# Attention rebuilt around DVE block transposes: two key halves with a rescaled merge, V staged through a DRAM tile, and a new step schedule

A Trainium2 kernel in Tile, reviewed for correctness before it was run.

## The reference

~~~python
import numpy as np
import jax
import jax.numpy as jnp
def _softmax(x, axis=-1):
    return jax.nn.softmax(x, axis=axis)
def _gelu(x):
    return jax.nn.gelu(x, approximate=True)
def _silu(x):
    return jax.nn.silu(x)
def _sigmoid(x):
    return jax.nn.sigmoid(x)
def _layernorm(x, axis=-1, eps=1e-05):
    m = jnp.mean(x, axis=axis, keepdims=True)
    v = jnp.var(x, axis=axis, keepdims=True)
    return (x - m) / jnp.sqrt(v + eps)
def _scatter_add(tgt, idx, src, axis=0):
    return tgt.at[idx].add(src)
def _segment_sum(src, seg, n):
    return jax.ops.segment_sum(src, seg, n)
kernel_name = 'mk_seq_postln_d1_jaxref_r4_a7640d'
def setup_inputs(seed: int=0):
    np.random.seed(seed)
    _w = jnp.asarray
    def _L0_attn_setup():
        import jax, jax.numpy as jnp
        import numpy as np
        B, S, D, H = (2, 512, 512, 16)
        HD = D // H
        key = jax.random.key(seed)
        kx, kq, kk, kv, ko = jax.random.split(key, 5)
        scale = 1.0 / np.sqrt(D)
        return {'x': jax.random.normal(kx, (B, S, D), dtype=jnp.float32), 'wq': jax.random.normal(kq, (D, D), dtype=jnp.float32) * scale, 'wk': jax.random.normal(kk, (D, D), dtype=jnp.float32) * scale, 'wv': jax.random.normal(kv, (D, D), dtype=jnp.float32) * scale, 'wo': jax.random.normal(ko, (D, D), dtype=jnp.float32) * scale}
    _L0_attn_in = _L0_attn_setup()
    def _L0_ffn_setup():
        import jax, jax.numpy as jnp
        import numpy as np
        RANK = 64
        SCALING = 1.0 / RANK
        TEMPERATURE = 1.0
        key = jax.random.key(seed)
        k_x, k_a, k_b, k_w = jax.random.split(key, 4)
        B_, S, D = (4, 512, 512)
        E, R, O = (8, RANK, 512)
        x = jax.random.normal(k_x, (B_, S, D), dtype=jnp.float32)
        A = jax.random.normal(k_a, (E, R, D), dtype=jnp.float32) * (1.0 / np.sqrt(D))
        Bw = jax.random.normal(k_b, (E, O, R), dtype=jnp.float32) * 0.02
        Wr = jax.random.normal(k_w, (E, D), dtype=jnp.float32) * (1.0 / np.sqrt(D))
        br = jnp.zeros((E,), dtype=jnp.float32)
        return {'x': x, 'A': A, 'B': Bw, 'Wr': Wr, 'br': br}
    _L0_ffn_in = _L0_ffn_setup()
    _d = {'L0_attn_x': _L0_attn_in['x'], 'L0_attn_wq': _L0_attn_in['wq'], 'L0_attn_wk': _L0_attn_in['wk'], 'L0_attn_wv': _L0_attn_in['wv'], 'L0_attn_wo': _L0_attn_in['wo'], 'L0_ffn_A': _L0_ffn_in['A'], 'L0_ffn_B': _L0_ffn_in['B'], 'L0_ffn_Wr': _L0_ffn_in['Wr'], 'L0_ffn_br': _L0_ffn_in['br']}
    _x0 = _d['L0_attn_x']
    _d['L0_attn_x'] = jax.random.normal(jax.random.fold_in(jax.random.key(seed), 1), (4, 1024, 512), dtype=_x0.dtype)
    del _x0
    return _d
def reference(L0_attn_x, L0_attn_wq, L0_attn_wk, L0_attn_wv, L0_attn_wo, L0_ffn_A, L0_ffn_B, L0_ffn_Wr, L0_ffn_br):
    def _L0_attn_ref(x, wq, wk, wv, wo):
        import jax, jax.numpy as jnp
        import numpy as np
        B, S, D, H = (2, 512, 512, 16)
        HD = D // H
        bsz, seqlen, dim = x.shape
        xq = (x @ wq.T).reshape(bsz, seqlen, H, HD)
        xk = (x @ wk.T).reshape(bsz, seqlen, H, HD)
        xv = (x @ wv.T).reshape(bsz, seqlen, H, HD)
        scores = jnp.einsum('bqhd,bkhd->bhqk', xq, xk)
        probs = jax.nn.softmax(scores.astype(jnp.float32), axis=-1).astype(xq.dtype)
        out = jnp.einsum('bhqk,bkhd->bqhd', probs, xv).reshape(bsz, seqlen, dim)
        return out @ wo.T
    def _L0_ffn_ref(x, A, B, Wr, br):
        import jax, jax.numpy as jnp
        import numpy as np
        RANK = 64
        SCALING = 1.0 / RANK
        TEMPERATURE = 1.0
        batch, seq, d = x.shape
        E, out_dim = (B.shape[0], B.shape[1])
        x_flat = x.reshape(-1, d)
        logits = (x_flat @ Wr.T + br) / TEMPERATURE
        probs = jax.nn.softmax(logits, axis=-1)
        expert_idx = jnp.argmax(probs, axis=-1)
        expert_weight = jnp.max(probs, axis=-1)
        h = jnp.einsum('nd,erd->ner', x_flat, A)
        y = jnp.einsum('ner,eor->neo', h, B) * SCALING
        sel = jnp.take_along_axis(y, expert_idx[:, None, None], axis=1)[:, 0, :]
        out_flat = sel * expert_weight[:, None]
        return out_flat.reshape(batch, seq, out_dim)
    x = L0_attn_x
    x = _layernorm(x + _L0_attn_ref(x, L0_attn_wq, L0_attn_wk, L0_attn_wv, L0_attn_wo), axis=-1)
    x = _layernorm(x + _L0_ffn_ref(x, L0_ffn_A, L0_ffn_B, L0_ffn_Wr, L0_ffn_br), axis=-1)
    return x
_drawn_inputs = setup_inputs
def setup_inputs(seed=0):
    import zlib
    import numpy as np
    out = dict(_drawn_inputs(seed))
    spreads = {'L0_ffn_br': (0.0, 0.8)}
    factors = {'L0_ffn_A': 8.0, 'L0_ffn_B': 8.0, 'L0_ffn_Wr': 8.0}
    for name, (base, spread) in spreads.items():
        noise = np.random.default_rng([zlib.crc32(name.encode()), seed]).standard_normal(out[name].shape)
        drawn = base * np.exp(spread * noise) if base else spread * noise
        out[name] = jnp.asarray(drawn.astype(out[name].dtype))
    for name, factor in factors.items():
        out[name] = (out[name] * factor).astype(out[name].dtype)
    return out
~~~

## The kernel before

This version passed the check below.

~~~python
from contextlib import ExitStack
import concourse.bass as bass
import concourse.tile as tile
from concourse import mybir
from concourse.bass import ts
from concourse.masks import make_identity
from concourse._compat import with_exitstack
F32 = mybir.dt.float32
BF16 = mybir.dt.bfloat16
AF = mybir.ActivationFunctionType
ALU = mybir.AluOpType
AX = mybir.AxisListType
PSUM = bass.MemoryType.PSUM
P = 128
HD = 32
GH = P // HD
QC = 256
NP = 3
EPS = 1e-5
def keep_order(tc):
    last = {}
    for i in list(tc.nc.cur_bb.bb.instructions):
        if i.engine in last:
            tc.add_manual_dep(
                i,
                last[i.engine].name,
                mybir.DependencyInfo(mybir.DependencyClass.NoSync, mybir.DependencyReason.DATA),
                reason="program order",
            )
        last[i.engine] = i
@with_exitstack
def attention_then_experts(
    ctx: ExitStack,
    tc: tile.TileContext,
    x: bass.AP,
    xt: bass.AP,
    wq: bass.AP,
    wk: bass.AP,
    wv: bass.AP,
    wo: bass.AP,
    wa: bass.AP,
    wb: bass.AP,
    wr: bass.AP,
    br: bass.AP,
    out: bass.AP,
    rank: int,
):
    nc = tc.nc
    pe, act, dve, pool, sync = nc.tensor, nc.scalar, nc.vector, nc.gpsimd, nc.sync
    B, S, D = x.shape
    E = wr.shape[1]
    C = D // P
    NK = S // P
    NQ = S // QC
    TQ = QC // P
    NS = 2 * NK
    HT = NK // 2
    assert E * rank == D and P % rank == 0 and NS == NQ * NK // 2
    scaling = 1.0 / rank
    const = ctx.enter_context(tc.tile_pool(name="const", bufs=1))
    work = ctx.enter_context(tc.tile_pool(name="work", bufs=2))
    psum = ctx.enter_context(tc.tile_pool(name="psum", bufs=1, space=PSUM))
    banks = [psum.tile([P, 512], F32, tag=f"bank{i}", name=f"bank{i}") for i in range(8)]
    turn_of = [0]
    def bank():
        turn_of[0] += 1
        return banks[(turn_of[0] - 1) % len(banks)]
    def weight(name, src):
        w = const.tile([P, C, src.shape[1]], F32, tag=name, name=name)
        return w, lambda eng: eng.dma_start(w, src.rearrange("(c p) o -> p c o", p=P))
    def load_xt(b, n):
        t = work.tile([P, C, QC], F32, tag="xT", name="xT", bufs=3)
        sync.dma_start(t, xt[b].rearrange("(c p) s -> p c s", p=P)[:, :, ts(n, QC)])
        return t
    wq_sb, load_wq = weight("wq", wq)
    wk_sb, load_wk = weight("wk", wk)
    wv_sb, load_wv = weight("wv", wv)
    wo_sb, load_wo = weight("wo", wo)
    wr_sb, load_wr = weight("wr", wr)
    wa_sb, load_wa = weight("wa", wa)
    wb_sb, load_wb = weight("wb", wb)
    load_wq(sync)
    load_wk(act)
    ident = const.tile([P, P], F32, tag="ident", name="ident")
    make_identity(nc, ident)
    ident_b = const.tile([P, P], BF16, tag="ident_b", name="ident_b")
    pool.tensor_copy(ident_b, ident)
    ones_b = const.tile([P, P], BF16, tag="ones_b", name="ones_b")
    pool.memset(ones_b, 1.0)
    ones = const.tile([P, HD], F32, tag="ones", name="ones")
    pool.memset(ones, 1.0)
    power = const.tile([P, TQ], F32, tag="power", name="power")
    pool.memset(power, -0.5)
    rev = const.tile([P, TQ, E], F32, tag="rev", name="rev")
    for e in range(E):
        pool.memset(rev[:, :, e], float(E - e))
    expand_f = work.tile([NP * E, D], F32, tag="both", name="expand_f")
    pool.memset(expand_f, 0.0)
    for i in range(NP):
        pool.affine_select(
            out=expand_f.rearrange("p (e r) -> p e r", r=rank),
            in_=expand_f.rearrange("p (e r) -> p e r", r=rank),
            compare_op=ALU.not_equal,
            fill=1.0,
            base=-i * E,
            pattern=[[-1, E], [0, rank]],
            channel_multiplier=1,
        )
    expand = const.tile([NP * E, D], BF16, tag="expand", name="expand")
    pool.tensor_copy(expand, expand_f)
    spread_m = [const.tile([P, HT, GH, HD], BF16, tag=f"sm{i}", name=f"sm{i}") for i in range(2)]
    for t in spread_m:
        pool.memset(t, 0.0)
    load_wv(nc.gpsimd)
    load_wo(nc.gpsimd)
    load_wr(nc.gpsimd)
    load_wa(nc.gpsimd)
    load_wb(nc.gpsimd)
    br_sb = const.tile([P, E], F32, tag="br", name="br_sb")
    nc.gpsimd.dma_start(br_sb, br.to_broadcast((P, E)))
    def split(n, parts, name):
        pool.tensor_copy(parts[0], n)
        r = n
        for i in range(1, NP):
            rest = work.tile(list(n.shape), F32, tag=name, name=name, bufs=4)
            pool.tensor_tensor(rest, r, parts[i - 1], ALU.subtract)
            pool.tensor_copy(parts[i], rest)
            r = rest
    units = [(b, g) for b in range(B) for g in range(C)]
    qk, vS, mT, aT, top, probs, dens = {}, {}, {}, {}, {}, {}, {}
    def project_qk(u, n):
        b, g = units[u]
        s = {}
        def load():
            s["x"] = load_xt(b, n)
        def run():
            if n == 0:
                qk[u] = work.tile([P, 2, S], F32, tag="qk", name="qk", bufs=3)
            ps = bank()
            for i, w in enumerate((wq_sb, wk_sb)):
                for c in range(C):
                    pe.matmul(
                        ps[:, ts(i, QC)], w[:, c, ts(g, P)], s["x"][:, c, :], start=(c == 0), stop=(c == C - 1)
                    )
            act.copy(qk[u][:, :, ts(n, QC)], ps.rearrange("p (i q) -> p i q", q=QC))
        return load, run
    def project_v(b, n):
        s = {}
        def load():
            s["x"] = load_xt(b, n)
        def row(t):
            def f():
                if n == 0 and t == 0:
                    vS[b] = [work.tile([P, NK, D // 2], F32, tag="v", name="v", bufs=3) for _ in range(2)]
                ps = bank()
                for c in range(C):
                    pe.matmul(ps, s["x"][:, c, ts(t, P)], wv_sb[:, c, :], start=(c == 0), stop=(c == C - 1))
                for i in range(2):
                    act.copy(vS[b][i][:, n * TQ + t, :], ps[:, ts(i, D // 2)])
            return f
        return [(load if t == 0 else None, row(t)) for t in range(TQ)]
    def scores(u, s):
        t, n = divmod(s, 2)
        if s == 0:
            top[u] = work.tile([P, NK, GH, 2], F32, tag="top", name="top")
        tiles = [bank() for _ in range(GH)]
        for j, ps in enumerate(tiles):
            r = slice(j * HD, (j + 1) * HD)
            pe.matmul(ps, qk[u][r, 0, ts(t, P)], qk[u][r, 1, ts(n, 512)], start=True, stop=True)
        for j, ps in enumerate(tiles):
            dve.tensor_reduce(top[u][:, t, j, n : n + 1], ps, axis=AX.X, op=ALU.max, negate=True)
        if s % (NS // 2) == NS // 2 - 1:
            h = s // (NS // 2)
            m = work.tile([P, HT, GH], F32, tag="m", name="m")
            parts = [spread_m[h][:, :, :, i] for i in range(NP)]
            dve.tensor_reduce(m, top[u][:, ts(h, HT), :, :], axis=AX.X, op=ALU.min)
            split(m, parts, "mrest")
    def turn_m(u, h):
        ps = bank()
        for t in range(HT):
            pe.matmul(
                ps[:, ts(t, P)], spread_m[h][:, t, :, :].rearrange("p j i -> p (j i)"), ident_b, start=True, stop=True
            )
        mT[u, h] = work.tile([P, HT * P], BF16, tag="mT", name="mT", bufs=3)
        act.copy(mT[u, h], ps)
    def weigh(u, s):
        c, kp = divmod(s, NK // 2)
        h, off = divmod(c * QC, HT * P)
        tiles = [bank() for _ in range(GH)]
        rows = [slice(j * HD, (j + 1) * HD) for j in range(GH)]
        for j, ps in enumerate(tiles):
            r = slice(j * HD, j * HD + NP)
            pe.matmul(
                ps.rearrange("p (k q) -> p k q", q=QC),
                ones_b[r, :],
                mT[u, h][r, off : off + QC].unsqueeze(1).to_broadcast((NP, 2, QC)),
                start=True,
                stop=False,
            )
        for k in range(2):
            for r, ps in zip(rows, tiles):
                pe.matmul(
                    ps[:, ts(k, QC)],
                    qk[u][r, 1, ts(2 * kp + k, P)],
                    qk[u][r, 0, ts(c, QC)],
                    start=False,
                    stop=(k == 1),
                )
        pr = work.tile([P, 2, GH, QC], F32, tag="probs", name="probs", bufs=5)
        probs[u, c, kp] = pr
        for j, ps in enumerate(tiles):
            act.activation(pr[:, :, j, :], ps.rearrange("p (k q) -> p k q", q=QC), AF.Exp)
        if kp == 0:
            dens[u, c] = work.tile([P, GH * QC], F32, tag="dens", name="dens")
            pool.tensor_add(
                dens[u, c],
                pr[:, 0].rearrange("p j q -> p (j q)"),
                pr[:, 1].rearrange("p j q -> p (j q)"),
            )
        else:
            for k in range(2):
                pool.tensor_add(dens[u, c], dens[u, c], pr[:, k].rearrange("p j q -> p (j q)"))
    def combine(u, c):
        b, g = units[u]
        ps = bank()
        v = vS[b][g // 2]
        for k in range(NK):
            for j in range(GH):
                col = (g % 2) * P + j * HD
                pe.matmul(
                    ps[j * HD : (j + 1) * HD, 0:QC],
                    v[:, k, col : col + HD],
                    probs[u, c, k // 2][:, k % 2, j, :],
                    start=(k == 0),
                    stop=(k == NK - 1),
                )
        for j in range(GH):
            pe.matmul(
                ps[j * HD : (j + 1) * HD, QC : 2 * QC], ones, dens[u, c][:, ts(j, QC)], start=True, stop=True
            )
        both = work.tile([P, 2 * QC], F32, tag="both", name="both")
        act.copy(both, ps)
        dve.reciprocal(both[:, QC:], both[:, QC:])
        aT[b, g, c] = work.tile([P, QC], F32, tag="aT", name="aT", bufs=17)
        dve.tensor_mul(aT[b, g, c], both[:, :QC], both[:, QC:])
    def after(b, n, late=False):
        s = {"h": {}}
        every = (P, TQ, E)
        def load():
            for t in range(TQ):
                s["h"][t] = work.tile([P, D], F32, tag="h", name="h", bufs=6)
                sync.dma_start(s["h"][t], x[b, ts(n * TQ + t, P), :])
        def stats(t):
            if t == 0:
                s["mv"] = work.tile([P, TQ, 2], F32, tag="mv", name="mv")
            st = work.tile([P, 6], F32, tag="st", name="st")
            dve.bn_stats(st, s["h"][t])
            dve.bn_aggr(s["mv"][:, t, :], st)
            if t == TQ - 1:
                var = work.tile([P, TQ], F32, tag="var", name="var")
                pool.tensor_scalar_add(var, s["mv"][:, :, 1], EPS)
                s["rstd"] = work.tile([P, TQ], F32, tag="rstd", name="rstd")
                pool.tensor_tensor(s["rstd"], var, power, ALU.pow)
        def norm():
            for t in range(TQ):
                dve.tensor_scalar(
                    s["h"][t], s["h"][t], s["mv"][:, t, 0:1], s["rstd"][:, t : t + 1], ALU.subtract, ALU.mult
                )
        def project(t):
            def f():
                ps = bank()
                for c in range(C):
                    pe.matmul(ps, aT[b, c, n][:, ts(t, P)], wo_sb[:, c, :], start=(c == 0), stop=(c == C - 1))
                dve.tensor_add(s["h"][t], ps, s["h"][t])
                stats(t)
            return f
        def turn():
            if late:
                room = work.tile([P, 2, GH, QC], F32, tag="probs", name="room", bufs=5)
                s["hT"], s["u"] = room[:, 0], room[:, 1]
            else:
                s["hT"] = work.tile([P, C, QC], F32, tag="hT", name="hT", bufs=1)
            for t in range(TQ):
                ps = bank()
                for c in range(C):
                    pe.transpose(ps[:, ts(c, P)], s["h"][t][:, ts(c, P)], ident)
                act.copy(s["hT"][:, :, ts(t, P)], ps.rearrange("p (c q) -> p c q", q=P))
        def logits():
            ps = bank()[:, : TQ * E].rearrange("p (t e) -> p t e", e=E)
            for t in range(TQ):
                for c in range(C):
                    pe.matmul(
                        ps[:, t, :], s["hT"][:, c, ts(t, P)], wr_sb[:, c, :], start=(c == 0), stop=(c == C - 1)
                    )
            lg = s["lg"] = work.tile([P, TQ, E], F32, tag="lg", name="lg")
            dve.tensor_add(lg, ps, br_sb.unsqueeze(1).to_broadcast(every))
            best = work.tile([P, TQ], F32, tag="best", name="best")
            dve.tensor_reduce(best, lg, axis=AX.X, op=ALU.max)
            dve.tensor_sub(lg, lg, best.unsqueeze(2).to_broadcast(every))
            s["ex"] = work.tile([P, TQ, E], F32, tag="ex", name="ex")
            act.activation(s["ex"], lg, AF.Exp)
        def gate():
            lg = s["lg"]
            den = work.tile([P, TQ], F32, tag="den", name="den")
            dve.tensor_reduce(den, s["ex"], axis=AX.X, op=ALU.add)
            gt = work.tile([P, TQ], F32, tag="gate", name="gate")
            dve.reciprocal(gt, den)
            dve.tensor_scalar_mul(gt, gt, scaling)
            pick = work.tile([P, TQ, E], F32, tag="pick", name="pick")
            dve.tensor_scalar(pick, lg, 0.0, None, ALU.is_equal)
            dve.tensor_mul(pick, pick, rev)
            first = work.tile([P, TQ], F32, tag="first", name="first")
            dve.tensor_reduce(first, pick, axis=AX.X, op=ALU.max)
            dve.tensor_tensor(pick, pick, first.unsqueeze(2).to_broadcast(every), ALU.is_equal)
            dve.tensor_mul(pick, pick, gt.unsqueeze(2).to_broadcast(every))
            s["g3"] = work.tile([P, TQ, NP, E], BF16, tag="g3", name="g3")
            parts = [s["g3"][:, :, i, :] for i in range(NP)]
            split(pick, parts, "grest")
        def turn_gate():
            ps = bank()
            for t in range(TQ):
                pe.matmul(
                    ps[: NP * E, ts(t, P)],
                    s["g3"][:, t, :, :].rearrange("p i e -> p (i e)"),
                    ident_b,
                    start=True,
                    stop=True,
                )
            s["gT"] = work.tile([NP * E, QC], BF16, tag="gT", name="gT")
            act.copy(s["gT"], ps[: NP * E, :QC])
        def up(k2):
            def f():
                if k2 == 0 and not late:
                    s["u"] = work.tile([P, C, QC], F32, tag="u", name="u", bufs=1)
                u = s["u"][:, ts(k2, 2), :]
                pg, ps = bank(), bank()
                for i in range(2):
                    pe.matmul(pg[:, ts(i, QC)], expand[:, ts(2 * k2 + i, P)], s["gT"], start=True, stop=True)
                act.copy(u, pg.rearrange("p (i q) -> p i q", q=QC))
                for i in range(2):
                    for c in range(C):
                        pe.matmul(
                            ps[:, ts(i, QC)],
                            wa_sb[:, c, ts(2 * k2 + i, P)],
                            s["hT"][:, c, :],
                            start=(c == 0),
                            stop=(c == C - 1),
                        )
                dve.tensor_mul(u, ps.rearrange("p (i q) -> p i q", q=QC), u)
            return f
        def down(t):
            def f():
                ps = bank()
                for k in range(C):
                    pe.matmul(ps, s["u"][:, k, ts(t, P)], wb_sb[:, k, :], start=(k == 0), stop=(k == C - 1))
                dve.tensor_add(s["h"][t], ps, s["h"][t])
                stats(t)
            return f
        def store():
            norm()
            for t in range(TQ):
                sync.dma_start(out[b, ts(n * TQ + t, P), :], s["h"][t])
        first = [project(t) for t in range(TQ)]
        light = [norm, turn, logits, gate, turn_gate]
        second = [up(k) for k in range(C // 2)] + [down(t) for t in range(TQ)]
        return load, first, light, second, store
    steps = [(u, s) for u in range(-1, len(units)) for s in range(NS)]
    fill = {at: [] for at in range(len(steps) + NS)}
    small = {at: [] for at in range(len(steps) + 8 * NS)}
    early = {at: [] for at in range(len(steps) + NS)}
    def at(u, s):
        return (u + 1) * NS + s
    def put(where, load, run):
        fill[where].append(run)
        if load:
            early[max(where - 2, 0)].append(load)
    free = {u: [] for u in range(-1, len(units) + 1)}
    for u in range(-1, len(units)):
        slots = list(range(NS))
        if u >= 0:
            for c in range(NQ):
                where = at(u, (c + 1) * (NS // NQ))
                fill.setdefault(where, []).append(lambda u=u, c=c: combine(u, c))
            slots = [s for s in slots if s % (NS // NQ)]
        if u == -1:
            others = [p for n in range(NQ) for p in project_v(0, n)]
            others += [project_qk(1, n) for n in range(NQ)]
            for i, (load, run) in enumerate(others):
                put(at(-1, (i * NS) // len(others)), load, run)
            continue
        b, g = units[u]
        for n in range(NQ):
            if u + 2 < len(units):
                put(at(u, 4 * n + 1), *project_qk(u + 2, n))
        slots = [s for s in slots if s % 4 != 1]
        if g >= C // 2 and b + 1 < B:
            vs = [p for n in range(NQ) for p in project_v(b + 1, n)]
            mine = vs[(g - C // 2) * NK // 2 : (g - C // 2 + 1) * NK // 2]
            for i, p in enumerate(mine):
                put(at(u, 4 * i + 2), *p)
            slots = [s for s in slots if s % 4 != 2]
        free[u] = slots
    def pipeline(blocks):
        order = list(blocks[0][1])
        for i, blk in enumerate(blocks):
            if i + 1 < len(blocks):
                order += blocks[i + 1][1]
            order += blk[3]
        return order
    def place(blocks, places, delays):
        order = pipeline(blocks)
        seat = {}
        for where, run in zip(places, order):
            fill.setdefault(where, []).append(run)
            seat[id(run)] = where
        before = 0
        for load, first, light, second, store in blocks:
            early.setdefault(max(seat[id(first[0])] - 3, 0), []).append(load)
            w = max(seat[id(first[-1])], before) + 1
            before = seat[id(second[C // 2 - 1])]
            for i, f in enumerate(light):
                small.setdefault(w + delays[i], []).append(f)
            assert w + delays[-1] <= seat[id(second[0])], "too near"
            small.setdefault(seat[id(second[-1])] + 1, []).append(store)
    for b in range(1, B):
        places = [at(u, s) for u in range(b * C, (b + 1) * C) for s in free[u]]
        place([after(b - 1, n) for n in range(NQ)], places, (0, 1, 2, 3, 5))
    for n in range(NQ):
        load, run = project_qk(0, n)
        load()
        run()
    for i, (u, s) in enumerate(steps):
        for f in early.get(i, []):
            f()
        if u >= 0:
            weigh(u, s)
        if u + 1 < len(units):
            scores(u + 1, s)
        for h in range(2):
            if u + 1 < len(units) and s == h * (NS // 2) + NS // 2 - 1:
                small.setdefault(i + 3, []).insert(0, lambda u=u, h=h: turn_m(u + 1, h))
        for f in small.get(i, []):
            f()
        for f in fill.get(i, []):
            f()
    for f in small.get(len(steps), []) + fill.get(len(steps), []):
        f()
    blocks = [after(B - 1, n, late=True) for n in range(NQ)]
    order, loads = [], {0: [0, 1]}
    for n, part in ((0, 1), (1, 1), (2, 1), (0, 3), (1, 3), (3, 1), (2, 3), (3, 3)):
        if (n, part) in ((1, 1), (1, 3)):
            loads[len(order) + part // 2 * 2] = [n + 1 + part // 2]
        order += [(n, f) for f in blocks[n][part]]
    waiting = {}
    for i, (n, f) in enumerate(order):
        for k in loads.get(i, []):
            blocks[k][0]()
        if f is blocks[n][3][0]:
            for g in waiting.pop(n, []):
                g()
        f()
        for k in list(waiting):
            waiting[k].pop(0)()
            if not waiting[k]:
                del waiting[k]
        if f is blocks[n][1][-1]:
            waiting[n] = blocks[n][2][:-1] + [lambda: None, blocks[n][2][-1]]
        if f is blocks[n][3][-1]:
            waiting[n] = [blocks[n][4]]
    for g in sum(waiting.values(), []):
        g()
    keep_order(tc)
def kernel(
    L0_attn_x, L0_attn_wq, L0_attn_wk, L0_attn_wv, L0_attn_wo, L0_ffn_A, L0_ffn_B, L0_ffn_Wr, L0_ffn_br
):
    import numpy as np
    import concourse.bacc as bacc
    from concourse.bass_utils import run_bass_kernel_spmd
    x, A, Bw, br = (np.asarray(a) for a in (L0_attn_x, L0_ffn_A, L0_ffn_B, L0_ffn_br))
    E, R, D = A.shape
    layouts = {
        "x": x,
        "xt": x.transpose(0, 2, 1),
        "wq": np.asarray(L0_attn_wq).T,
        "wk": np.asarray(L0_attn_wk).T,
        "wv": np.asarray(L0_attn_wv).T,
        "wo": np.asarray(L0_attn_wo).T,
        "wa": A.reshape(E * R, D).T,
        "wb": Bw.transpose(0, 2, 1).reshape(E * R, -1),
        "wr": np.asarray(L0_ffn_Wr).T,
        "br": br.reshape(1, E),
    }
    nc = bacc.Bacc("TRN2", target_bir_lowering=False, num_devices=1)
    arrays, args = {}, []
    for name, a in layouts.items():
        a = np.ascontiguousarray(a)
        arrays[f"in_{name}"] = a
        args.append(nc.dram_tensor(f"in_{name}", a.shape, mybir.dt.from_np(a.dtype), kind="ExternalInput").ap())
    args.append(nc.dram_tensor("out_0", x.shape, F32, kind="ExternalOutput").ap())
    with tile.TileContext(nc) as tc:
        attention_then_experts(tc, *args, R)
    r = run_bass_kernel_spmd(nc, [arrays], core_ids=[0])
    return r.results[0]["out_0"]
~~~

## The change

The change computes each score once, with queries on partitions. It exponentiates each half of the keys against that half's own maximum, takes the denominator from `accum_out`, and turns the weights with 32×32 DVE transposes instead of a second QK matmul. V goes through a DRAM tile so that each 32-key block can be reloaded onto all four partition quadrants, which lets the weight-times-V product run as sixteen 32×32 PE tiles. The two halves are merged by factors `exp(max_n - max)/total`, transposed on the PE. The schedule is rewritten around one 16-step loop per (batch, head group).

~~~diff
--- before.py
+++ after.py
@@ -53,13 +53,16 @@
     NK = S // P
     NQ = S // QC
     TQ = QC // P
     NS = 2 * NK
-    HT = NK // 2
-    assert E * rank == D and P % rank == 0 and NS == NQ * NK // 2
+    KH = S // 2
+    TH = NK // 2
+    KB = KH // HD
+    assert E * rank == D and P % rank == 0 and NS == 4 * TH
     scaling = 1.0 / rank
     const = ctx.enter_context(tc.tile_pool(name="const", bufs=1))
     work = ctx.enter_context(tc.tile_pool(name="work", bufs=2))
+    dram = ctx.enter_context(tc.tile_pool(name="dram", bufs=1, space=bass.MemoryType.DRAM))
     psum = ctx.enter_context(tc.tile_pool(name="psum", bufs=1, space=PSUM))
     banks = [psum.tile([P, 512], F32, tag=f"bank{i}", name=f"bank{i}") for i in range(8)]
     turn_of = [0]
     def bank():
@@ -84,18 +87,14 @@
     ident = const.tile([P, P], F32, tag="ident", name="ident")
     make_identity(nc, ident)
     ident_b = const.tile([P, P], BF16, tag="ident_b", name="ident_b")
     pool.tensor_copy(ident_b, ident)
-    ones_b = const.tile([P, P], BF16, tag="ones_b", name="ones_b")
-    pool.memset(ones_b, 1.0)
-    ones = const.tile([P, HD], F32, tag="ones", name="ones")
-    pool.memset(ones, 1.0)
     power = const.tile([P, TQ], F32, tag="power", name="power")
     pool.memset(power, -0.5)
     rev = const.tile([P, TQ, E], F32, tag="rev", name="rev")
     for e in range(E):
         pool.memset(rev[:, :, e], float(E - e))
-    expand_f = work.tile([NP * E, D], F32, tag="both", name="expand_f")
+    expand_f = work.tile([NP * E, D], F32, tag="o", name="expand_f", bufs=4)
     pool.memset(expand_f, 0.0)
     for i in range(NP):
         pool.affine_select(
             out=expand_f.rearrange("p (e r) -> p e r", r=rank),
@@ -107,11 +106,8 @@
             channel_multiplier=1,
         )
     expand = const.tile([NP * E, D], BF16, tag="expand", name="expand")
     pool.tensor_copy(expand, expand_f)
-    spread_m = [const.tile([P, HT, GH, HD], BF16, tag=f"sm{i}", name=f"sm{i}") for i in range(2)]
-    for t in spread_m:
-        pool.memset(t, 0.0)
     load_wv(nc.gpsimd)
     load_wo(nc.gpsimd)
     load_wr(nc.gpsimd)
     load_wa(nc.gpsimd)
@@ -126,17 +122,17 @@
             pool.tensor_tensor(rest, r, parts[i - 1], ALU.subtract)
             pool.tensor_copy(parts[i], rest)
             r = rest
     units = [(b, g) for b in range(B) for g in range(C)]
-    qk, vS, mT, aT, top, probs, dens = {}, {}, {}, {}, {}, {}, {}
+    qk, vS, vR, aT, top, den, raw, turned, outs, factor = {}, {}, {}, {}, {}, {}, {}, {}, {}, {}
     def project_qk(u, n):
         b, g = units[u]
         s = {}
         def load():
             s["x"] = load_xt(b, n)
         def run():
             if n == 0:
-                qk[u] = work.tile([P, 2, S], F32, tag="qk", name="qk", bufs=3)
+                qk[u] = work.tile([P, 2, S], F32, tag="qk", name="qk", bufs=2)
             ps = bank()
             for i, w in enumerate((wq_sb, wk_sb)):
                 for c in range(C):
                     pe.matmul(
@@ -150,100 +146,107 @@
             s["x"] = load_xt(b, n)
         def row(t):
             def f():
                 if n == 0 and t == 0:
-                    vS[b] = [work.tile([P, NK, D // 2], F32, tag="v", name="v", bufs=3) for _ in range(2)]
+                    vS[b] = dram.tile([C, HD, NK * GH, P], F32, tag=f"v{b}", name=f"v{b}")
                 ps = bank()
                 for c in range(C):
                     pe.matmul(ps, s["x"][:, c, ts(t, P)], wv_sb[:, c, :], start=(c == 0), stop=(c == C - 1))
-                for i in range(2):
-                    act.copy(vS[b][i][:, n * TQ + t, :], ps[:, ts(i, D // 2)])
+                rows = work.tile([P, D], F32, tag="v", name="v")
+                act.copy(rows, ps)
+                for r in range(GH):
+                    sync.dma_start(
+                        vS[b][:, :, (n * TQ + t) * GH + r, :].rearrange("g a c -> a g c"),
+                        rows[ts(r, HD), :].rearrange("a (g c) -> a g c", c=P),
+                    )
             return f
         return [(load if t == 0 else None, row(t)) for t in range(TQ)]
+    def load_v(u, n):
+        b, g = units[u]
+        vR[u, n] = work.tile([P, KB, P], F32, tag="vR", name="vR")
+        for i in range(P // HD):
+            sync.dma_start(vR[u, n][ts(i, HD)], vS[b][g, :, ts(n, KB), :])
     def scores(u, s):
-        t, n = divmod(s, 2)
+        n, t = divmod(s, NK)
         if s == 0:
-            top[u] = work.tile([P, NK, GH, 2], F32, tag="top", name="top")
+            top[u] = work.tile([P, 2, NK, GH], F32, tag="top", name="top")
+            den[u] = work.tile([P, 2, NK, GH], F32, tag="dens", name="dens")
         tiles = [bank() for _ in range(GH)]
         for j, ps in enumerate(tiles):
             r = slice(j * HD, (j + 1) * HD)
-            pe.matmul(ps, qk[u][r, 0, ts(t, P)], qk[u][r, 1, ts(n, 512)], start=True, stop=True)
+            pe.matmul(ps, qk[u][r, 0, ts(t, P)], qk[u][r, 1, ts(n, KH)], start=True, stop=True)
+        raw[u, s] = work.tile([P, GH, KH], F32, tag="raw", name="raw")
         for j, ps in enumerate(tiles):
-            dve.tensor_reduce(top[u][:, t, j, n : n + 1], ps, axis=AX.X, op=ALU.max, negate=True)
-        if s % (NS // 2) == NS // 2 - 1:
-            h = s // (NS // 2)
-            m = work.tile([P, HT, GH], F32, tag="m", name="m")
-            parts = [spread_m[h][:, :, :, i] for i in range(NP)]
-            dve.tensor_reduce(m, top[u][:, ts(h, HT), :, :], axis=AX.X, op=ALU.min)
-            split(m, parts, "mrest")
-    def turn_m(u, h):
-        ps = bank()
-        for t in range(HT):
-            pe.matmul(
-                ps[:, ts(t, P)], spread_m[h][:, t, :, :].rearrange("p j i -> p (j i)"), ident_b, start=True, stop=True
+            dve.tensor_reduce(top[u][:, n, t, j : j + 1], ps, axis=AX.X, op=ALU.max, negate=True)
+            act.activation(
+                raw[u, s][:, j, :],
+                ps,
+                AF.Exp,
+                bias=top[u][:, n, t, j : j + 1],
+                accum_out=den[u][:, n, t, j : j + 1],
             )
-        mT[u, h] = work.tile([P, HT * P], BF16, tag="mT", name="mT", bufs=3)
-        act.copy(mT[u, h], ps)
-    def weigh(u, s):
-        c, kp = divmod(s, NK // 2)
-        h, off = divmod(c * QC, HT * P)
-        tiles = [bank() for _ in range(GH)]
-        rows = [slice(j * HD, (j + 1) * HD) for j in range(GH)]
-        for j, ps in enumerate(tiles):
-            r = slice(j * HD, j * HD + NP)
-            pe.matmul(
-                ps.rearrange("p (k q) -> p k q", q=QC),
-                ones_b[r, :],
-                mT[u, h][r, off : off + QC].unsqueeze(1).to_broadcast((NP, 2, QC)),
-                start=True,
-                stop=False,
+    def turn_weights(u, s):
+        n, t = divmod(s, NK)
+        h, t = divmod(t, TH)
+        if t == 0:
+            turned[u, n, h] = [
+                work.tile([P, TH, GH, KH // 2], F32, tag=f"turned{i}", name=f"turned{i}", bufs=1) for i in range(2)
+            ]
+        for i in range(2):
+            dve.transpose(turned[u, n, h][i][:, t], raw[u, s][:, :, ts(i, KH // 2)])
+    def combine(u, n, h):
+        tiles = [bank() for _ in range(P // HD)]
+        for k in range(KB):
+            i, kb = divmod(k, KB // 2)
+            for j in range(GH):
+                for q, ps in enumerate(tiles):
+                    r = slice(q * HD, (q + 1) * HD)
+                    pe.matmul(
+                        ps[ts(j, HD), : TH * HD].rearrange("p (t q) -> p t q", q=HD),
+                        vR[u, n][r, k, ts(j, HD)],
+                        turned[u, n, h][i][r, :, j, ts(kb, HD)],
+                        start=(k == 0),
+                        stop=(k == KB - 1),
+                    )
+        o = work.tile([P, TH, P // HD, HD], F32, tag="o", name="o", bufs=4)
+        outs[u, n, h] = o
+        for q, ps in enumerate(tiles):
+            act.copy(o[:, :, q, :], ps[:, : TH * HD].rearrange("p (t q) -> p t q", q=HD))
+    def factors(u, h):
+        every = (P, 2, TH, GH)
+        nm, dn = top[u][:, :, ts(h, TH), :], den[u][:, :, ts(h, TH), :]
+        low = work.tile([P, TH, GH], F32, tag="low", name="low")
+        dve.tensor_reduce(low, nm.rearrange("p n t j -> p t j n"), axis=AX.X, op=ALU.min)
+        w = work.tile([P, 2, TH, GH], F32, tag="w", name="w")
+        pool.tensor_tensor(w, low.unsqueeze(1).to_broadcast(every), nm, ALU.subtract)
+        act.activation(w, w, AF.Exp)
+        wd = work.tile([P, 2, TH, GH], F32, tag="wd", name="wd")
+        pool.tensor_mul(wd, w, dn)
+        total = work.tile([P, TH, GH], F32, tag="total", name="total")
+        pool.tensor_add(total, wd[:, 0], wd[:, 1])
+        dve.reciprocal(total, total)
+        f = work.tile([P, 2, TH, GH, HD], F32, tag="f", name="f", bufs=1)
+        for n in range(2):
+            pool.tensor_tensor(
+                f[:, n],
+                w[:, n].unsqueeze(3).to_broadcast((P, TH, GH, HD)),
+                total.unsqueeze(3).to_broadcast((P, TH, GH, HD)),
+                ALU.mult,
             )
-        for k in range(2):
-            for r, ps in zip(rows, tiles):
-                pe.matmul(
-                    ps[:, ts(k, QC)],
-                    qk[u][r, 1, ts(2 * kp + k, P)],
-                    qk[u][r, 0, ts(c, QC)],
-                    start=False,
-                    stop=(k == 1),
-                )
-        pr = work.tile([P, 2, GH, QC], F32, tag="probs", name="probs", bufs=5)
-        probs[u, c, kp] = pr
-        for j, ps in enumerate(tiles):
-            act.activation(pr[:, :, j, :], ps.rearrange("p (k q) -> p k q", q=QC), AF.Exp)
-        if kp == 0:
-            dens[u, c] = work.tile([P, GH * QC], F32, tag="dens", name="dens")
-            pool.tensor_add(
-                dens[u, c],
-                pr[:, 0].rearrange("p j q -> p (j q)"),
-                pr[:, 1].rearrange("p j q -> p (j q)"),
-            )
-        else:
-            for k in range(2):
-                pool.tensor_add(dens[u, c], dens[u, c], pr[:, k].rearrange("p j q -> p (j q)"))
-    def combine(u, c):
+        factor[u, h] = f
+    def turn_factors(u, h):
         b, g = units[u]
-        ps = bank()
-        v = vS[b][g // 2]
-        for k in range(NK):
-            for j in range(GH):
-                col = (g % 2) * P + j * HD
-                pe.matmul(
-                    ps[j * HD : (j + 1) * HD, 0:QC],
-                    v[:, k, col : col + HD],
-                    probs[u, c, k // 2][:, k % 2, j, :],
-                    start=(k == 0),
-                    stop=(k == NK - 1),
-                )
-        for j in range(GH):
-            pe.matmul(
-                ps[j * HD : (j + 1) * HD, QC : 2 * QC], ones, dens[u, c][:, ts(j, QC)], start=True, stop=True
-            )
-        both = work.tile([P, 2 * QC], F32, tag="both", name="both")
-        act.copy(both, ps)
-        dve.reciprocal(both[:, QC:], both[:, QC:])
-        aT[b, g, c] = work.tile([P, QC], F32, tag="aT", name="aT", bufs=17)
-        dve.tensor_mul(aT[b, g, c], both[:, :QC], both[:, QC:])
+        t = work.tile([P, 2, TH * P], F32, tag="ft", name="ft", bufs=1)
+        for n in range(2):
+            ps = bank()
+            for i in range(TH):
+                pe.transpose(ps[:, ts(i, P)], factor[u, h][:, n, i].rearrange("p j d -> p (j d)"), ident)
+            act.copy(t[:, n], ps)
+        o = [outs[u, n, h].rearrange("p t q d -> p (t q d)") for n in range(2)]
+        for n in range(2):
+            pool.tensor_mul(o[n], o[n], t[:, n])
+        aT[b, g, h] = work.tile([P, TH * P], F32, tag="aT", name="aT", bufs=9)
+        pool.tensor_add(aT[b, g, h], o[0], o[1])
     def after(b, n, late=False):
         s = {"h": {}}
         every = (P, TQ, E)
         def load():
@@ -262,22 +265,25 @@
                 s["rstd"] = work.tile([P, TQ], F32, tag="rstd", name="rstd")
                 pool.tensor_tensor(s["rstd"], var, power, ALU.pow)
         def norm():
             for t in range(TQ):
-                dve.tensor_scalar(
+                pool.tensor_scalar(
                     s["h"][t], s["h"][t], s["mv"][:, t, 0:1], s["rstd"][:, t : t + 1], ALU.subtract, ALU.mult
                 )
         def project(t):
             def f():
                 ps = bank()
                 for c in range(C):
-                    pe.matmul(ps, aT[b, c, n][:, ts(t, P)], wo_sb[:, c, :], start=(c == 0), stop=(c == C - 1))
+                    pe.matmul(
+                        ps, aT[b, c, n // 2][:, ts(n % 2 * TQ + t, P)], wo_sb[:, c, :], start=(c == 0), stop=(c == C - 1)
+                    )
                 dve.tensor_add(s["h"][t], ps, s["h"][t])
                 stats(t)
             return f
         def turn():
             if late:
-                room = work.tile([P, 2, GH, QC], F32, tag="probs", name="room", bufs=5)
+                tag = ("raw", "turned0", "raw", "turned1")[n]
+                room = work.tile([P, 2, C, QC], F32, tag=tag, name="room", bufs=2 if tag == "raw" else 1)
                 s["hT"], s["u"] = room[:, 0], room[:, 1]
             else:
                 s["hT"] = work.tile([P, C, QC], F32, tag="hT", name="hT", bufs=1)
             for t in range(TQ):
@@ -363,44 +369,39 @@
         first = [project(t) for t in range(TQ)]
         light = [norm, turn, logits, gate, turn_gate]
         second = [up(k) for k in range(C // 2)] + [down(t) for t in range(TQ)]
         return load, first, light, second, store
-    steps = [(u, s) for u in range(-1, len(units)) for s in range(NS)]
-    fill = {at: [] for at in range(len(steps) + NS)}
-    small = {at: [] for at in range(len(steps) + 8 * NS)}
-    early = {at: [] for at in range(len(steps) + NS)}
-    def at(u, s):
-        return (u + 1) * NS + s
+    steps = [(u, s) for u in range(len(units)) for s in range(NS)]
+    N = len(steps)
+    fill = {i: [] for i in range(N + NS)}
+    small = {i: [] for i in range(N + 8 * NS)}
+    early = {i: [] for i in range(N + NS)}
     def put(where, load, run):
         fill[where].append(run)
         if load:
             early[max(where - 2, 0)].append(load)
-    free = {u: [] for u in range(-1, len(units) + 1)}
-    for u in range(-1, len(units)):
-        slots = list(range(NS))
-        if u >= 0:
-            for c in range(NQ):
-                where = at(u, (c + 1) * (NS // NQ))
-                fill.setdefault(where, []).append(lambda u=u, c=c: combine(u, c))
-            slots = [s for s in slots if s % (NS // NQ)]
-        if u == -1:
-            others = [p for n in range(NQ) for p in project_v(0, n)]
-            others += [project_qk(1, n) for n in range(NQ)]
-            for i, (load, run) in enumerate(others):
-                put(at(-1, (i * NS) // len(others)), load, run)
-            continue
-        b, g = units[u]
-        for n in range(NQ):
-            if u + 2 < len(units):
-                put(at(u, 4 * n + 1), *project_qk(u + 2, n))
-        slots = [s for s in slots if s % 4 != 1]
+    free = {}
+    for u, (b, g) in enumerate(units):
+        first = u * NS
+        for k in range(4):
+            n, h = divmod(k, 2)
+            fill[first + 4 * k + 5].append(lambda u=u, n=n, h=h: combine(u, n, h))
+        for n in range(2):
+            early[first + 4 * n + 1].append(lambda u=u, n=n: load_v(u, n))
+        for h in range(2):
+            small[first + 4 * h + 12].append(lambda u=u, h=h: factors(u, h))
+            small[first + 4 * h + 14].append(lambda u=u, h=h: turn_factors(u, h))
+        if u + 1 < len(units):
+            for n in range(NQ):
+                put(first + 4 * n + 3, *project_qk(u + 1, n))
+        free[u] = [first + s for s in range(NS) if s % 2 == 0]
         if g >= C // 2 and b + 1 < B:
             vs = [p for n in range(NQ) for p in project_v(b + 1, n)]
-            mine = vs[(g - C // 2) * NK // 2 : (g - C // 2 + 1) * NK // 2]
-            for i, p in enumerate(mine):
-                put(at(u, 4 * i + 2), *p)
-            slots = [s for s in slots if s % 4 != 2]
-        free[u] = slots
+            for i, p in enumerate(vs[(g - C // 2) * NK // 2 : (g - C // 2 + 1) * NK // 2]):
+                put(first + 4 * i + 2, *p)
+            free[u] = [i for i in free[u] if i % 4 == 0]
+    for i, p in enumerate(p for n in range(NQ) for p in project_v(0, n)):
+        put(i // 2, *p)
     def pipeline(blocks):
         order = list(blocks[0][1])
         for i, blk in enumerate(blocks):
             if i + 1 < len(blocks):
@@ -422,30 +423,23 @@
                 small.setdefault(w + delays[i], []).append(f)
             assert w + delays[-1] <= seat[id(second[0])], "too near"
             small.setdefault(seat[id(second[-1])] + 1, []).append(store)
     for b in range(1, B):
-        places = [at(u, s) for u in range(b * C, (b + 1) * C) for s in free[u]]
+        places = [i for u in range(b * C, (b + 1) * C) for i in free[u]]
         place([after(b - 1, n) for n in range(NQ)], places, (0, 1, 2, 3, 5))
     for n in range(NQ):
         load, run = project_qk(0, n)
         load()
         run()
-    for i, (u, s) in enumerate(steps):
+    for i in range(N + 3):
         for f in early.get(i, []):
             f()
-        if u >= 0:
-            weigh(u, s)
-        if u + 1 < len(units):
-            scores(u + 1, s)
-        for h in range(2):
-            if u + 1 < len(units) and s == h * (NS // 2) + NS // 2 - 1:
-                small.setdefault(i + 3, []).insert(0, lambda u=u, h=h: turn_m(u + 1, h))
-        for f in small.get(i, []):
+        if i < N:
+            scores(*steps[i])
+        if 0 < i <= N:
+            turn_weights(*steps[i - 1])
+        for f in small.get(i, []) + fill.get(i, []):
             f()
-        for f in fill.get(i, []):
-            f()
-    for f in small.get(len(steps), []) + fill.get(len(steps), []):
-        f()
     blocks = [after(B - 1, n, late=True) for n in range(NQ)]
     order, loads = [], {0: [0, 1]}
     for n, part in ((0, 1), (1, 1), (2, 1), (0, 3), (1, 3), (3, 1), (2, 3), (3, 3)):
         if (n, part) in ((1, 1), (1, 3)):
~~~

## The check

The check is the build for the chip, then a run in the instruction-level simulator with its race detector on. The run must end, and the outputs must be finite and agree with the reference within bounds. The ways it can end:

A. it passes
B. a data race: two accesses to the same memory (SBUF, PSUM or DRAM) that nothing orders, a PSUM bank conflict among them
C. a semaphore race: a wait that different increments can meet, or an increment or clear that is not ordered with a wait and can change what the wait sees
D. deadlock or hang: instructions wait on each other for ever, whether the build finds the cycle, the simulator stops, or the run times out
E. NaN or inf turns up in an output or on the way
F. wrong values: finite, but they differ from the reference by more than the check allows
G. a read of memory that was never written or still holds another tile's data, or an access out of bounds
H. the build refuses the kernel: no space, an operand or instruction that the hardware rules do not allow, or a check of the builder such as low-precision accumulation
I. the chip stops the program with an error

## The review, before the run

Sizes: S=1024, C=4, NK=8, NQ=4, TQ=2, NS=16, KH=512, TH=4, KB=16, N=256.

**V through DRAM (least trusted).** `row(t)` writes key tile T = `n * TQ + t` into blocks 4T..4T+3 of `vS[b]`. `load_v(u, n)` reads `vS[b][g, :, ts(n, KB), :]`, so n=0 needs blocks 0..15, which are key tiles 0..3.

For batch 0 the writers are placed by `put(i // 2, *p)`:
- tiles 0 and 1 in `fill[0]`
- tiles 2 and 3 in `fill[1]`
- tiles 4 and 5 in `fill[2]`
- tiles 6 and 7 in `fill[3]`

The reader comes from `early[first + 4 * n + 1]`, so `load_v(0, 0)` is in `early[1]`. The main loop runs `early.get(i, [])` first in an iteration and `fill.get(i, [])` last. At i=1 the load is therefore traced after `fill[0]` but before `fill[1]`, and blocks 8..15 have no writer yet.

Tile orders accesses as traced, so it protects this read from the later writes (WAR) rather than making it wait for them. Both sides issue from `sync`, and `keep_order` pins that order. Half of `vR[0, 0]` thus comes from DRAM that was never written, which the simulator holds as NaN.

`combine(0, 0, 0)` and `combine(0, 0, 1)` use k=8..15 of that tile as `lhsT`. Every query of head group 0 in batch 0 becomes NaN, and the `wo` projection and layernorm spread it over all of batch 0's rows.

The other V loads are safe:
- `load_v(0, 1)` is in `early[5]`, after `fill[3]`.
- Batch 1's rows are written at steps 34..62, and its first load is at 65. Later batches repeat this.

**`turned0/1`, one slot each.** Group k+1's first transpose is at step 4k+5, just before `combine` of group k in the same iteration. DVE waits there for PE. The PE work before that combine is `scores` and sometimes `logits`, and neither needs a later DVE result. With 4+1+4 banks, the last combine bank reuses the first score bank, whose readers precede the blocked transpose. No cycle.

**`xT`, three slots.** At `early[1]`, v1, v2 and the q/k load are live, so v3 waits for the matmuls of `fill[1]`. Those matmuls need nothing queued behind v3 on `sync`. Safe.

**Other slots.**
- `o` peaks at 3 of 4.
- `aT` peaks at 8 of 9: by the first new tile at step 14, the projections of n=0,1 at steps 0..6 have released the four old h=0 tiles.
- `h` peaks at 6 of 6.
- `qk`, `raw`, `top` and `vR` each fit in two.
- The tightest "too near" assertion is 8 <= 8.

**PSUM.** In `combine`, row tile q owns its own bank and head j its own quadrant. Each `start=(k == 0)` therefore clears only its own accumulation group, matching the zero region in the Trainium skill's PSUM page. `scores` also uses one bank per row tile.

**Layouts.** A block transpose gives `turned[q*32+a, t, j, kb*32+b] = raw[q*32+b, j, i*256+kb*32+a]`, which matches `vR[r, k]` with k = 8i+kb. Factor columns (t, q) match `o`. `project` selects half `n // 2` and tile `n % 2 * TQ + t` correctly.

**Numerics.** `low` is the negated overall maximum, so w = exp(max_n − max) is at most 1 and `total` is positive. The merge is exact algebra in fp32.

**Space.** Const takes about 50 KiB and work about 154 KiB per partition, under the roughly 208 KiB usable in the Trainium skill's SBUF page. PSUM is exactly eight banks.

**Build rules.** The strided three-dimensional fp32 operand of `dve.transpose` and the `pool.tensor_scalar` with pointer scalars are new, but no rule shown forbids them.

The early read is certain from the schedule. The open point is whether it is reported as NaN reaching a computation or as a read of unwritten memory. Since unwritten bytes read as NaN, NaN is the likelier first symptom.

Chances: A 2%, B 2%, C 1%, D 3%, E 57%, F 4%, G 25%, H 5%, I 1%.

Forecast: E

## The result

The version produced NaN or inf.

~~~text
NonfiniteError: v0_187 has 32768 nan elements, 50%
~~~

## The repair

A later version passed the same check. Against the failing version:

~~~diff
--- before.py
+++ after.py
@@ -386,7 +386,7 @@
             n, h = divmod(k, 2)
             fill[first + 4 * k + 5].append(lambda u=u, n=n, h=h: combine(u, n, h))
         for n in range(2):
-            early[first + 4 * n + 1].append(lambda u=u, n=n: load_v(u, n))
+            early[first + 4 * n + (1 if u else 3)].append(lambda u=u, n=n: load_v(u, n))
         for h in range(2):
             small[first + 4 * h + 12].append(lambda u=u, h=h: factors(u, h))
             small[first + 4 * h + 14].append(lambda u=u, h=h: turn_factors(u, h))
~~~

## Why

The fault is a placement in the schedule: the first reload of V for batch 0 is traced before half of its source has been written.

The reader is `early[first + 4 * n + 1].append(lambda u=u, n=n: load_v(u, n))`. For u=0, n=0 this is `early[1]`. It reads `vS[b][g, :, ts(n, KB), :]` with KB=16, so blocks 0 to 15 of the DRAM tile.

The writer is `row(t)`. For key tile T = `n * TQ + t` it fills blocks 4T to 4T+3, so the reload needs key tiles 0 to 3. Batch 0's rows are placed by `put(i // 2, *p)`:
- tiles 0 and 1 in `fill[0]`
- tiles 2 and 3 in `fill[1]`
- tiles 4 and 5 in `fill[2]`
- tiles 6 and 7 in `fill[3]`

Each iteration of the main loop runs `early.get(i, [])` first and `small.get(i, []) + fill.get(i, [])` last. When iteration 1 reaches `load_v(0, 0)`, only `fill[0]` has been traced. Blocks 0 to 7 have a writer and blocks 8 to 15 have none.

Tile derives its waits from accesses already traced. It can hold the later writes of blocks 8 to 15 behind this read, but it cannot make the read wait for them. Both sides are issued by `sync`, and `keep_order` keeps that engine's instructions in traced order.

The message fits this by count. The source of one reload DMA is 32 × 16 × 128 = 65536 elements. The unwritten part is 32 × 8 × 128 = 32768 elements, exactly half. `v0_187` matches the tile named by `name=f"v{b}"` for b=0.

The count also rules out other candidates. The whole V tile of a batch has 4 × 32 × 32 × 128 = 524288 elements, and a full `vR` tile has 128 × 16 × 128 = 262144. Half of either is not 32768. So the check appears to have stopped on the DMA's view of its source, before any matmul used the values.

The repair changes one line: the offset becomes `(1 if u else 3)`. For u=0 the two reloads move to `early[3]` and `early[7]`. `early[3]` runs after `fill[1]`, so all sixteen blocks have writers, and Tile now sees an ordinary read after write. The reload still precedes its first consumer, `combine(0, 0, 0)` in `fill[5]`.

This cures the order; it does not only silence the check. The repaired version passed the same check, values included.

The move of `load_v(0, 1)` from step 5 to step 7 was not needed for correctness. Its last writers are in `fill[3]`, already ahead of `early[5]`. Its first consumer is `combine(0, 1, 0)` in `fill[13]`, so the delay does no harm. Units with u above 0 keep offset 1. The rest of batch 0 loads from step 17 on, and batch 1's rows are written by step 62 with the first load at 65.

An offset of 2 for u=0 would also put the first reload after `fill[1]`; not run.

The evidence does not settle which of the four DMAs in `load_v`, which read the same source, raised the error, nor what the suffix 187 counts.

## On a chip

It would do harm on a chip too: the code issues the reload before the writes of blocks 8 to 15, so batch 0's first head group would be computed with whatever the DRAM tile held before. This rests on the order in the code; nothing shown says what such memory holds on a chip, so the result could be finite and wrong rather than NaN, with no error raised.

## The review in hindsight

The review named the cause and the letter. The deciding step was to list the `fill` slot of every V row and compare it with the slot of the read: "At i=1 the load is therefore traced after `fill[0]` but before `fill[1]`, and blocks 8..15 have no writer yet." It then closed the usual escape by noting that Tile orders accesses as traced, so the read would not wait for later writes. Its clearance of the later batches agrees with the repair, which leaves their loads in place. Its clearance of `load_v(0, 1)` agrees with the slots counted above, though the repair moves that load too.

One detail differs. The review followed the NaN through `combine`, the `wo` projection and layernorm, and weighed "NaN reaching a computation" against a read of unwritten memory. The message names the V tile itself, and its count is that of one reload's source, so the NaN was apparently caught at the DMA. The numbers for that were at hand: 16 blocks read, 8 written, 50%.

## What to carry to other kernels

When data is staged through a DRAM tile and a hand-made schedule places producer and consumer, list for each consumer the exact range it reads and the slot that writes each part, including the order of lists within one step. Check the first trip separately: here the steady-state offset was sound for every later unit, and only the first unit ran beside its own producers. Tile orders accesses as they are traced, so a read placed before its write is not repaired by waiting. When a check reports a count and a percentage, match it against the shapes of the views, since that can identify the access.
